# A change to a kernel

A Trainium2 kernel in raw Bass. Each change is traced through the code before it is run; then its result is given, and at the end why.

## The inputs

From the reference program:

~~~python
kernel_name = 'mk_macaron_d1_jaxref_r4_55c593'
_drawn_inputs = setup_inputs
def setup_inputs(seed: int=0):
    np.random.seed(seed)
    _w = jnp.asarray
    def _L0_attn_setup():
        import jax, jax.numpy as jnp
        import numpy as np
        B, L, D = (4, 512, 512)
        E, N, DT, DC = (1024, 16, 128, 4)
        EPS = 1e-05
        key = jax.random.key(seed)
        ks = jax.random.split(key, 12)
        s = lambda k, shape, scale: jax.random.normal(k, shape, jnp.float32) * scale
        return {'x': jax.random.normal(ks[0], (B, L, D), jnp.float32), 'norm_w': jnp.ones((D,), jnp.float32), 'W_skip': s(ks[1], (E, D), 0.02), 'W_in': s(ks[2], (E, D), 0.02), 'conv_w': s(ks[3], (E, 1, DC), 0.1), 'conv_b': jnp.zeros((E,), jnp.float32), 'Wd1': s(ks[4], (DT, E), 0.02), 'Wd2': s(ks[5], (E, DT), 0.02), 'bd2': jnp.zeros((E,), jnp.float32), 'WB': s(ks[6], (N, E), 0.02), 'WC': s(ks[7], (N, E), 0.02), 'A_log': s(ks[8], (E, N), 0.5), 'W_D': jnp.ones((E,), jnp.float32), 'W_out': s(ks[9], (D, E), 0.02)}
    _L0_attn_in = _L0_attn_setup()
    def _L0_ffn_setup():
        import jax, jax.numpy as jnp
        import numpy as np
        def _sparsify_2to4(h):
            B, S, I = h.shape
            g = h.reshape(B, S, I // 4, 4)
            a = jnp.abs(g)
            _, idx = jax.lax.top_k(a, 2)
            pos = jnp.arange(4)
            mask = (pos == idx[..., 0:1]) | (pos == idx[..., 1:2])
            return (g * mask.astype(g.dtype)).reshape(B, S, I)
        key = jax.random.key(seed)
        k1, k2, k3, k4 = jax.random.split(key, 4)
        B, S, H, I = (4, 512, 512, 2048)
        x = jax.random.normal(k1, (B, S, H), dtype=jnp.float32)
        w_gate = jax.random.normal(k2, (H, I), dtype=jnp.float32) / np.sqrt(H)
        w_up = jax.random.normal(k3, (H, I), dtype=jnp.float32) / np.sqrt(H)
        w_down = jax.random.normal(k4, (I, H), dtype=jnp.float32) / np.sqrt(I)
        return {'x': x, 'w_gate': w_gate, 'w_up': w_up, 'w_down': w_down}
    _L0_ffn_in = _L0_ffn_setup()
    _d = {'L0_attn_x': _L0_attn_in['x'], 'L0_attn_norm_w': _L0_attn_in['norm_w'], 'L0_attn_W_skip': _L0_attn_in['W_skip'], 'L0_attn_W_in': _L0_attn_in['W_in'], 'L0_attn_conv_w': _L0_attn_in['conv_w'], 'L0_attn_conv_b': _L0_attn_in['conv_b'], 'L0_attn_Wd1': _L0_attn_in['Wd1'], 'L0_attn_Wd2': _L0_attn_in['Wd2'], 'L0_attn_bd2': _L0_attn_in['bd2'], 'L0_attn_WB': _L0_attn_in['WB'], 'L0_attn_WC': _L0_attn_in['WC'], 'L0_attn_A_log': _L0_attn_in['A_log'], 'L0_attn_W_D': _L0_attn_in['W_D'], 'L0_attn_W_out': _L0_attn_in['W_out'], 'L0_ffn_w_gate': _L0_ffn_in['w_gate'], 'L0_ffn_w_up': _L0_ffn_in['w_up'], 'L0_ffn_w_down': _L0_ffn_in['w_down']}
    _x0 = _d['L0_attn_x']
    _d['L0_attn_x'] = jax.random.normal(jax.random.fold_in(jax.random.key(seed), 1), (8, 512, 512), dtype=_x0.dtype)
    del _x0
    return _d
def setup_inputs(seed=0):
    import zlib
    import numpy as np
    out = dict(_drawn_inputs(seed))
    spreads = {'L0_attn_norm_w': (1.0, 0.2),
     'L0_attn_conv_b': (0.0, 0.1),
     'L0_attn_bd2': (0.0, 0.1),
     'L0_attn_W_D': (1.0, 0.2)}
    factors = {}
    for name, (base, spread) in spreads.items():
        noise = np.random.default_rng([zlib.crc32(name.encode()), seed]).standard_normal(out[name].shape)
        drawn = base * np.exp(spread * noise) if base else spread * noise
        out[name] = jnp.asarray(drawn.astype(out[name].dtype))
    for name, factor in factors.items():
        out[name] = (out[name] * factor).astype(out[name].dtype)
    return out
~~~

## The kernel

This version passes the check below. Parts that the changes do not touch are left out, as marked.

~~~python
import numpy as np
import concourse.bass as bass
from concourse import mybir
from contextlib import ExitStack
B, L, D = 8, 512, 512
E, N, DT, DC = 1024, 16, 128, 4
I = 2048
P = 128
KD = D // P
KE = E // P
QUADS = I // (4 * P)
UNITS = N * KE
STEP = 2 * QUADS
RING = 3
SLOTS = 4
RAWS = 8
AHEAD = SLOTS - 1
EPS = 1e-05
C_NORM = 0
# ... lines 20 to 23 left out
C_WD = C_AL + KE * N
# ... lines 25 to 28 left out
START_JOBS = 2 + KE
# ... lines 30 to 32 left out
ADD_LAST = (15, 17, 18, 19)
# ... lines 34 to 42 stand in the diff
        self.reg = None
        self.start = None
        self.per = {}
    def count(self, name):
        return self.n.get(name, 0)
    def add(self, name, k=1):
        self.n[name] = self.count(name) + k
    def enter(self, reg, per):
        self.reg, self.per, self.start = reg, per, dict(self.n)
# ... lines 52 to 57 left out
    def at(self, name, value=None):
        value = self.count(name) if value is None else value
        if self.reg is None or not self.per.get(name):
            return max(value, 0)
        return self.reg * self.per[name] + value
class Body:
    def __init__(self, b, ffn1, ffn2, scan, project, norm_next, reg=None, steps=8):
        self.b, self.reg = b, reg
        self.kinds = ([("G" if ffn1 else None)] * 4 + [("F" if ffn2 else None)] * 4)[8 - steps:]
        self.scan, self.project, self.norm_next = scan, project, norm_next
        self.split = b == -1
        self.ticks = steps * STEP
        self.units = STEP * sum(k is not None for k in self.kinds)
        self.first_step = next((s for s, k in enumerate(self.kinds) if k), None)
        self.side = []
        self.at_tick = []
        for tick in range(self.ticks):
            s, q = divmod(tick, STEP)
            new = []
            if ffn2 and steps == 8 and tick in (NORM_F, NORM_F + 2):
# ... lines 78 to 98 stand in the diff
        return next(tick for tick, units in enumerate(self.units_at) if u in units)
    def row(self, offset):
        return self.b + offset if self.reg is None else self.reg + (self.b + offset)
def per_body():
    full = Body(1, True, True, True, True, True)
    per = {"product_ready": full.units + KD + START_JOBS, "side_ready": len(full.side)}
    banks = [BANK_DT, BANK_BC] + BANK_OUT + BANK_DL
    for k in range(4):
# ... lines 107 to 113 stand in the diff
    for name in ("conv_ready", "u_ready", "gated_ready"):
        per[name] = KE
# ... lines 116 to 130 stand in the diff
    f32, r32, bf16 = mybir.dt.float32, mybir.dt.float32r, mybir.dt.bfloat16
# ... lines 132 to 134 left out
    with ctx:
        def sb(name, shape, dt=f32):
            return ctx.enter_context(nc.sbuf_tensor(name, shape, dt))
# ... lines 138 to 140 left out
        x1_dram = nc.dram_tensor("x1_dram", [B, P, KD, L], f32).ap()
# ... lines 142 to 160 stand in the diff
        y = sb("y", [P, KE, L])
        delta = sb("delta", [P, KE, L])
        du = sb("du", [P, KE, L])
        Bb = [sb(f"Bb{k}", [P, L]) for k in range(2)]
        Cb = [sb(f"Cb{k}", [P, L]) for k in range(2)]
# ... lines 166 to 172 stand in the diff
        skb = [sq[:, k, :] for k in range(2)]
# ... lines 174 to 188 stand in the diff
            prologue()
# ... lines 190 to 206 left out
        def _(sp):
# ... lines 208 to 211 left out
            def load_raw(n):
                s, q = divmod(n, STEP)
                sp.dma_start(raw[n % RAWS], ffn_w[s, q // 2, q % 2]).then_inc(sem[f"raw_loaded_{n % RAWS}"], 16)
            def store_split(n):
# ... lines 216 to 221 stand in the diff
            def store_out(body):
                for k in range(2):
                    sp.wait_ge(sem[f"side_read_{k}"], w.at(f"side_read_{k}"))
                sp.dma_start(row_of(out, body, -1), F[:]).then_inc(sem["res_f_free"], 16)
                w.add("res_f_free", 16)
            def load_mam(k, src):
# ... lines 228 to 246 stand in the diff
                for tick in range(body.ticks):
# ... lines 248 to 253 stand in the diff
                                sp.wait_ge(sem["split_ready"], tick - 1)
# ... lines 255 to 257 left out
                    elif body.kinds[s]:
                        n = tick - STEP * body.first_step
# ... lines 260 to 269 stand in the diff
                    if body.project:
                        e, odd = divmod(tick - PROJECT + 2, 2)
                        if not odd and 0 <= e < KE:
                            if e < 2:
                                sp.wait_ge(sem["product_ready"], w.at("product_ready", g0))
                            else:
                                sp.wait_ge(sem["side_ready"], w.at("side_ready", s0 + body.index(("skip", e - 2)) + 1))
                            load_mam(e % 2, mam_w[e])
                        if tick == NORM_M + 2:
# ... lines 279 to 298 stand in the diff
                    k = body.index(("skip", e))
                    sp.wait_ge(sem[f"side_read_{k % 2}"], w.at(f"side_read_{k % 2}", uses[k % 2] + k // 2 + 1))
                    sp.dma_start(row_of(skip_dram, body, 1)[:, e, :], skb[e % 2]).then_inc(sem[f"skip_stored_{e % 2}"], 16)
                    w.add(f"skip_stored_{e % 2}", 16)
                e, odd = divmod(tick - PROJECT - 5, 2)
                if not odd and 0 <= e < KE:
# ... lines 305 to 311 stand in the diff
                done = w.count("product_ready")
                if body.scan:
                    if body.project:
                        sp.wait_ge(sem["side_ready"], w.at("side_ready", s0 + body.index(("skip", KE - 1)) + 1))
# ... lines 316 to 330 left out
                    sp.wait_ge(sem["bank_read_1"], w.at("bank_read_1", w.count("bank_read_1") + 2))
                    sp.dma_start(bc_dram, bcs).then_inc(sem["bc_stored"], 16)
# ... lines 333 to 335 left out
                    sp.wait_ge(sem["bc_stored"], w.at("bc_stored"))
# ... lines 337 to 342 left out
                for c in range(CHUNKS):
# ... lines 344 to 348 left out
                    if body.project:
                        if c == 0:
                            for k in range(2):
                                sp.wait_ge(sem[f"u_stored_{k}"], w.at(f"u_stored_{k}"))
                            if body.split:
                                sp.wait_ge(sem["split_ready"], body.units)
# ... lines 355 to 372 stand in the diff
            def head():
# ... lines 374 to 382 left out
            sp.wait_ge(sem["res_f_free"], w.at("res_f_free"))
            sp.wait_ge(sem["x1_stored"], w.at("x1_stored"))
# ... lines 385 to 388 left out
            sp.wait_ge(sem["bc_stored"], w.at("bc_stored"))
        @block.tensor
        def _(pe):
# ... lines 392 to 406 left out
            def side_product(pairs):
                bank = side_bank()
                for k, (lhsT, rhs) in enumerate(pairs):
                    mm = nc.tensor.matmul(bank[:], lhsT, rhs, start=(k == 0), stop=(k == len(pairs) - 1))
                mm.then_inc(sem["side_ready"], 1)
            def variance():
# ... lines 413 to 415 left out
                    pe.wait_ge(sem["squares_ready"], w.at("squares_ready"))
# ... lines 417 to 419 left out
                        mm.then_inc(sem["squares_read"], 1)
                mm.then_inc(sem["side_ready"], 1)
            def mean(x):
                side_product([(ones[:], x[:, k, :]) for k in range(KD)])
# ... lines 424 to 430 stand in the diff
                            pe.wait_ge(sem[f"side_read_{k}"], w.at(f"side_read_{k}"))
# ... lines 432 to 447 stand in the diff
                    if part == 0:
                        weights(f"mam_loaded_{e % 2}")
                        if e == 0:
                            pe.wait_ge(sem["normed_ready"], w.at("normed_ready"))
                    side_product([(wmam[e % 2][:, part + k, :], zm[:, k, :]) for k in range(KD)])
            out_read = {}
            def run(body, prev):
                for bank in range(4):
                    out_read[bank] = w.count(f"bank_read_{bank}")
                for tick in range(body.ticks):
                    s, q = divmod(tick, STEP)
                    if body.kinds[s]:
# ... lines 460 to 463 left out
                            pe.wait_ge(sem["normed_ready"], w.at("normed_ready"))
# ... lines 465 to 468 left out
                        hi, lo = wunit[q % SLOTS][:, 0], wunit[q % SLOTS][:, 1]
                        product(2 * (j % 2) + up_side, [(part[:, k, :], x[:, k, :]) for k in range(KD)
                                                        for part, x in ((hi, zhi), (hi, zlo), (lo, zhi))])
# ... lines 472 to 478 stand in the diff
                    w.add(f"bank_read_{BANK_DT}")
# ... lines 480 to 494 left out
                    pe.wait_ge(sem["x_loaded"], w.at("x_loaded"))
# ... lines 496 to 528 left out
                pe.wait_ge(sem["const_ready"], 1)
                w.add("x_loaded", 16)
                pe.wait_ge(sem["x_loaded"], w.at("x_loaded"))
# ... lines 532 to 538 left out
        def _(act):
            w = Walk()
            def squares(src, mean_at, half):
                if half == 0:
                    k = mean_at % 2
                    act.wait_ge(sem["normed_ready"], w.at("normed_ready"))
                    act.wait_ge(sem[f"side_read_{k}"], w.at(f"side_read_{k}", mean_at // 2 + 1))
                else:
                    w.add("squares_read")
                    act.wait_ge(sem["squares_read"], w.at("squares_read"))
                nc.scalar.activation(sq[:], src[:, 2 * half:2 * half + 2, :], ACT.Square).then_inc(sem["squares_ready"], 1)
            def root(var_at):
# ... lines 551 to 562 stand in the diff
            def split_high(n):
                act.wait_ge(sem[f"raw_loaded_{n % RAWS}"], 16 * (n // RAWS + 1))
                if n >= SLOTS:
# ... lines 566 to 577 stand in the diff
                n, e = divmod(u, KE)
                act.wait_ge(sem["state_ready"], w.at("state_ready", u0 + u - RING + 1))
                nc.scalar.activation(decay[u % RING][:], delta[:, e, :], ACT.Exp, scale=aneg[:, e, n:n + 1]).then_inc(sem["decay_ready"], 1)
            def run(body, prev):
# ... lines 582 to 584 left out
                    act.wait_ge(sem["delta_ready"], w.at("delta_ready"))
# ... lines 586 to 593 stand in the diff
                    act.wait_ge(sem[f"skip_stored_{e % 2}"], w.at(f"skip_stored_{e % 2}", k0 + 16 * (e // 2)))
                    nc.scalar.activation(skb[e % 2], side[k % 2][:], ACT.Silu).then_inc(sem[f"side_read_{k % 2}"], 1)
                def silu_u(e):
                    act.wait_ge(sem["conv_ready"], w.at("conv_ready", c0 + e + 1))
                    nc.scalar.activation(cv[e % 2][:], cv[e % 2][:], ACT.Silu).then_inc(sem["u_ready"], 1)
# ... lines 599 to 622 left out
                for tick in range(body.ticks + 1):
                    s, q = divmod(tick, STEP)
                    done = (s, q // 2 - 1) if q else (s - 1, 3)
                    done = done if q % 2 == 0 and tick and body.kinds[done[0]] else None
# ... lines 627 to 634 stand in the diff
                        project(tick)
# ... lines 636 to 645 left out
                    for u in units[2:]:
# ... lines 647 to 652 stand in the diff
                            act.wait_ge(sem["side_read_0"], w.at("side_read_0", (k + 2) // 2))
                            act.wait_ge(sem["side_read_1"], w.at("side_read_1", (k + 1) // 2))
                        act.wait_ge(sem["x1_stored"], w.at("x1_stored"))
                        act.dma_start(H[:], row_of(x1_dram, body, 0)).then_inc(sem["x1_loaded"], 16)
# ... lines 657 to 672 left out
                if body.scan:
                    act.wait_ge(sem["weighted_ready"], w.at("weighted_ready"))
# ... lines 675 to 680 stand in the diff
                    nc.scalar.activation(dts[:], main[BANK_DT][:], ACT.Copy).then_inc(sem[f"bank_read_{BANK_DT}"], 1)
# ... lines 682 to 703 left out
                act.wait_ge(sem["bc_stored"], w.at("bc_stored"))
# ... lines 705 to 710 left out
                act.wait_ge(sem["side_ready"], w.at("side_ready", w.count("side_ready")))
# ... lines 712 to 757 left out
        def _(dve):
# ... lines 759 to 763 left out
            def centre(k, at, x):
                dve.wait_ge(sem["side_ready"], w.at("side_ready", at + 1))
                nc.vector.tensor_tensor(zm[:], x[:], side[k][:].unsqueeze(1).broadcast_to([P, KD, L]),
                                        ALU.subtract).then_inc(sem[f"side_read_{k}"], 1)
            def add_eps(k, at):
                dve.wait_ge(sem["side_ready"], w.at("side_ready", at + 1))
# ... lines 770 to 778 left out
                nc.vector.tensor_tensor(zlo[:], zm[:], zhi[:], ALU.subtract).then_inc(sem["normed_ready"], 1)
                w.add("normed_ready")
            def split_low(n):
                dve.wait_ge(sem["high_ready"], n + 1)
                nc.vector.tensor_tensor(wunit[n % SLOTS][:, 1], raw[n % RAWS], wunit[n % SLOTS][:, 0],
                                        ALU.subtract).then_inc(sem["split_ready"], 1)
            def rms_eps(k, at):
                dve.wait_ge(sem["side_ready"], w.at("side_ready", at + 1))
# ... lines 787 to 792 left out
                last.then_inc(sem["normed_ready"], 1)
                w.add("normed_ready")
            def pair(s, j):
                gate, up_bank = 2 * (j % 2), 2 * (j % 2) + 1
                w.add("product_ready", 2)
# ... lines 798 to 804 stand in the diff
                w.add("magnitude_ready", 4)
                dve.wait_ge(sem["magnitude_ready"], w.at("magnitude_ready"))
                dve.wait_ge(sem["hidden_ready"], w.at("hidden_ready"))
# ... lines 808 to 812 left out
                    ins.then_inc(sem["quad_compared"], 1)
                    w.add("quad_compared")
                    dve.wait_ge(sem["quad_compared"], w.at("quad_compared"))
# ... lines 816 to 822 left out
            def select(s, members):
# ... lines 824 to 833 stand in the diff
# ... lines 834 to 840 left out
                if (q, part) == (3, 0):
# ... lines 842 to 852 stand in the diff
                dve.wait_ge(sem["side_ready"], w.at("side_ready", k + 1))
                nc.vector.scalar_tensor_tensor(dst[:, t, :], side[k % 2][:], 0.5, src[:, t, :],
                                               ALU.mult, ALU.add).then_inc(sem[f"side_read_{k % 2}"], 1)
            def convolve(body, s0, e, c0, v0):
# ... lines 857 to 863 stand in the diff
                    ins = nc.vector.scalar_tensor_tensor(c[:], x[:, k:k + L], tap(k), c[:], ALU.mult, ALU.add)
                    if k < DC - 1:
                        own(ins)
                ins.then_inc(sem["conv_ready"], 1)
# ... lines 868 to 891 left out
                    dve.wait_ge(sem["x1_loaded"], w.at("x1_loaded"))
# ... lines 893 to 916 left out
            def run(body, prev):
# ... lines 918 to 927 left out
                for tick in range(body.ticks + 1):
# ... lines 929 to 932 left out
                    if tick:
                        for key in body.at_tick[tick - 1]:
                            if key[0] == "down":
# ... lines 936 to 944 stand in the diff
                        mean_at, var_at = norms["F"]
                        if tick == NORM_F + 1:
                            centre(mean_at % 2, mean_at, H)
# ... lines 948 to 970 left out
                    sparse = s and body.kinds[s - 1]
                    if sparse:
# ... lines 973 to 980 stand in the diff
                    times_c(u0, UNITS - 1)
# ... lines 982 to 987 left out
            def tail(body, s0, c0, v0, norms):
# ... lines 989 to 995 stand in the diff
# ... lines 996 to 1013 left out
                if body.project:
# ... lines 1015 to 1018 left out
                    for half in range(2):
# ... lines 1020 to 1027 left out
                            dve.wait_ge(sem["product_ready"], bc_done)
# ... lines 1029 to 1035 stand in the diff
            def head(x):
# ... lines 1037 to 1042 left out
                inverse()
# ... lines 1044 to 1052 stand in the diff
                head(G)
# ... lines 1054 to 1059 left out
        def _(pool):
# ... lines 1061 to 1079 left out
            def run(body, prev):
# ... lines 1081 to 1087 left out
                for u in range(UNITS - RING, UNITS):
                    sum_states(u0, u)
# ... lines 1090 to 1099 stand in the diff
def kernel(L0_attn_x, L0_attn_norm_w, L0_attn_W_skip, L0_attn_W_in, L0_attn_conv_w, L0_attn_conv_b, L0_attn_Wd1,
# ... lines 1101 to 1108 left out
    down = a(L0_ffn_w_down).reshape(QUADS, P, 4, KD, P).transpose(0, 3, 1, 2, 4)
# ... lines 1110 to 1128 left out
~~~

## The check

Each version is built for the chip and then run in the instruction-level simulator with its race detector on. The run must end, and the outputs must be finite and agree with the reference within bounds. A version can fail by a data race, a semaphore race, a deadlock, NaN or inf, wrong values, a read of memory that it has not written, or a refusal by the build. The simulator fills memory that was never written with NaN and refuses most reads of bytes that still belong to an earlier tile.

## Change 1, to the kernel above

~~~diff
--- before.py
+++ after.py
@@ -34,9 +34,9 @@
 SQUARES_G, ROOT_G = 11, 14
 NORM_F = 3 * STEP
 FINISH_F = 4 * STEP
-NORM_M = 5 * STEP
-LOAD_H = 6 * STEP + 2
-PROJECT = 5 * STEP + 6
+NORM_M = 5 * STEP + 1
+LOAD_H = 6 * STEP + 4
+PROJECT = NORM_M + 6
 class Walk:
     def __init__(self):
         self.n = {}
@@ -78,21 +78,27 @@
                 new.append(("mean" if tick == NORM_F else "var", "F"))
             if project and tick in (NORM_M, NORM_M + 2):
                 new.append(("mean" if tick == NORM_M else "var", "M"))
-            if q >= 4 and s > 0 and self.kinds[s - 1]:
-                new.append(("down", s - 1, q - 4))
+            for ds, t in ((s - 1, q - 5), (s - 2, q + 3)):
+                if 0 <= t < KD and ds >= 0 and self.kinds[ds]:
+                    new.append(("down", ds, t))
             if project and 0 <= tick - PROJECT < 2 * KE:
                 e, skip = divmod(tick - PROJECT, 2)
                 new.append(("skip" if skip else "in", e))
             self.at_tick.append(new)
             self.side += new
-        passes = [(3 * KD if self.kinds[tick // STEP] else 2 * KD) + 4 * KD * len(self.at_tick[tick]) for tick in range(self.ticks)]
+        passes = [(3 * KD if self.kinds[tick // STEP] else 2 * KD) + sum(3 * KD if key[0] == "down" else 4 * KD for key in self.at_tick[tick])
+                  for tick in range(self.ticks)]
         self.lead = LEAD if scan else 0
         ends = [self.lead + (UNITS - LEAD) * sum(passes[:tick + 1]) // sum(passes) if scan else 0 for tick in range(self.ticks)]
         self.units_at = [range(a, b) for a, b in zip([self.lead] + ends, ends)]
+        if self.kinds[-1]:
+            self.side.append(("down", steps - 2, KD - 1))
         if norm_next:
             self.side += [("mean", "G"), ("var", "G")]
         if self.kinds[-1]:
             self.side += [("down", steps - 1, t) for t in range(KD)]
+    def down_tick(self, s, t):
+        return STEP * (s + 1) + 5 + t
     def index(self, key):
         return self.side.index(key)
     def tick_of(self, u):
@@ -107,7 +113,7 @@
         per[f"bank_read_{k}"] = full.units // 4 + banks.count(k)
     for k in range(2):
         per[f"side_read_{k}"] = len(full.side) // 2
-    per.update({"magnitude_ready": 32, "quad_compared": 8, "hidden_ready": 8, "squares_ready": 6, "squares_read": 3,
+    per.update({"magnitude_ready": 32, "quad_compared": 8, "selected_ready": 16, "hidden_high_ready": 16, "hidden_ready": 16, "squares_ready": 6, "squares_read": 3,
                 "root_ready": 3, "normed_ready": 3, "dve_step": 1 + 3 + 2 * 2 + 8 * 2 + KE * (DC - 1), "log_step": 4})
     for name in ("decay_ready", "input_ready", "state_ready", "weighted_ready", "sum_ready"):
         per[name] = UNITS
@@ -116,15 +122,15 @@
     per.update({"log_ready": 2, "delta_ready": 2, "du_ready": 2, "first_term_ready": CHUNKS, "gated_used": CHUNKS - 1})
     for k in range(SLOTS):
         per[f"unit_loaded_{k}"] = 16 * full.units // SLOTS
-    for t in range(KD):
-        per[f"down_loaded_{t}"] = 16 * 8
+    for k in range(2):
+        per[f"down_loaded_{k}"] = 16 * 8 * KD // 2
     for k in range(2):
         per[f"mam_loaded_{k}"] = 16 * ((KE + CHUNKS) // 2 + (k == 0))
         per[f"bc_loaded_{k}"] = 32 * N // 2
         per[f"u_stored_{k}"] = per[f"skip_stored_{k}"] = 16 * KE // 2
     for c in range(CHUNKS):
         per[f"y_loaded_{c}"] = 16
-    per.update({"bc_stored": 16, "x_loaded": 16, "x1_loaded": 16, "x1_stored": 16, "res_f_free": 16,
+    per.update({"bc_stored": 16, "x_loaded": 16, "residual_loaded": 16, "x1_loaded": 16, "x1_stored": 16, "res_f_free": 16,
                 "u_loaded_0": 16, "u_loaded_1": 16, "skip_loaded": 16})
     return per
 def build(nc, x_in, ffn_w, down_w, mam_w, out_w, wdt_in, wbc_in, wd2_in, small_in, out):
@@ -142,19 +148,23 @@
         skip_dram = nc.dram_tensor("skip_dram", [B, P, KE, L], f32).ap()
         u_dram = nc.dram_tensor("u_dram", [P, KE, L], f32).ap()
         hl_dram = nc.dram_tensor("hl_dram", [QUADS, 4, 2, P, 2, KD, P], f32).ap()
+        hl_down_dram = nc.dram_tensor("hl_down_dram", [QUADS, KD, P, 2, 4, P], f32).ap()
         wunit = [sb(f"wunit{k}", [P, 2, KD, P], r32) for k in range(SLOTS)]
-        wdown = [sb(f"wdown{t}", [P, 4, P]) for t in range(KD)]
+        wdown = [sb(f"wdown{k}", [P, 2, 4, P], r32) for k in range(2)]
         wmam = [sb(f"wmam{k}", [P, KE, P]) for k in range(2)]
         wbc = sb("wbc", [P, KE, 2 * N])
         wd2 = sb("wd2", [P, E])
         small = sb("small", [P, SMALL])
         aneg = sb("aneg", [P, KE, N])
         ones = sb("ones", [P, P])
-        G, H, F = (sb(name, [P, KD, L]) for name in ("res_g", "res_h", "res_f"))
+        G, H = (sb(name, [P, KD, L]) for name in ("res_g", "res_h"))
+        F = G
         zhi = sb("zhi", [P, KD, L], r32)
         zlo = sb("zlo", [P, KD, L], r32)
         zm = sb("zm", [P, KD, L])
-        h = [sb(f"h{k}", [P, 4, L]) for k in range(2)]
+        hraw = sb("hraw", [P, 5, L])
+        hhi = sb("hhi", [P, 4, L], r32)
+        hlo = sb("hlo", [P, 4, L], r32)
         ab = sb("ab", [P, 4, L])
         cmp = sb("cmp", [P, 6, L], bf16)
         wins = sb("wins", [P, 4, L], bf16)
@@ -166,7 +176,7 @@
         db = [sb(f"db{k}", [P, L]) for k in range(RING)]
         hs = [sb(f"hs{k}", [P, L]) for k in range(2)]
         pr = [sb(f"pr{k}", [P, L]) for k in range(RING)]
-        up = [sb(f"up{k}", [P, DC - 1 + L]) for k in range(2)]
+        up = sb("up", [P, DC - 1 + L])
         cv = [sb(f"cv{k}", [P, L]) for k in range(2)]
         sq = sb("sq", [P, 2, L])
         rt, rs = sq[:, 0, :], sq[:, 1, :]
@@ -174,15 +184,19 @@
         raw = [y[:, k, :].rearrange("p (k m) -> p k m", k=KD) for k in range(RAWS)]
         bcs = pr[0][0:2 * N, :]
         dts = hs[0]
-        soft = h[0]
+        soft = hraw[:, 0:4, :]
+        raw_down = [delta[:, k, :].rearrange("p (j d) -> p j d", j=4) for k in range(4)]
         main = [pb(f"main{k}") for k in range(4)]
         side = [pb(f"side{k}") for k in range(2)]
         decay = [pb("decay0"), pb("decay1"), sb("decay2", [P, L])]
         sem = {name: ctx.enter_context(nc.semaphore(name)) for name in
                ["params_loaded", "const_ready", "aneg_ready", "high_ready", "split_ready", *PER,
-                *(f"raw_loaded_{k}" for k in range(RAWS)), *(f"split_stored_{k}" for k in range(SLOTS))]}
+                "down_high_ready", "down_split_ready", *(f"raw_down_loaded_{k}" for k in range(4)),
+                *(f"down_stored_{k}" for k in range(2)), *(f"raw_loaded_{k}" for k in range(RAWS)), *(f"split_stored_{k}" for k in range(SLOTS))]}
         PARAMS = 3
         block = ctx.enter_context(nc.Block())
+        def member(s, j):
+            return hraw[:, 4 if j == 0 and s % 2 else j, :]
         def row_of(dram, body, offset):
             return dram[bass.ds(body.row(offset), 1)].rearrange("o p k t -> (o p) k t")
         def batches(eng, walk, run, prologue, epilogue):
@@ -216,6 +230,13 @@
                 s, q = divmod(n, STEP)
                 sp.wait_ge(sem["split_ready"], n + 1)
                 sp.dma_start(hl_dram[s, q // 2, q % 2], wunit[n % SLOTS][:].bitcast(f32)).then_inc(sem[f"split_stored_{n % SLOTS}"], 16)
+            def load_raw_down(d):
+                s, t = divmod(d, KD)
+                sp.dma_start(raw_down[d % 4], down_w[s, t]).then_inc(sem[f"raw_down_loaded_{d % 4}"], 16)
+            def store_down(d):
+                s, t = divmod(d, KD)
+                sp.wait_ge(sem["down_split_ready"], d + 1)
+                sp.dma_start(hl_down_dram[s, t], wdown[t % 2][:].bitcast(f32)).then_inc(sem[f"down_stored_{t % 2}"], 16)
             def load_bc(n):
                 for dst, row in ((Bb[n % 2], n), (Cb[n % 2], N + n)):
                     sp.dma_start(dst[:], bc_dram[row:row + 1, :].broadcast_to([P, L])).then_inc(sem[f"bc_loaded_{n % 2}"], 16)
@@ -228,19 +249,18 @@
                 sp.dma_start(wmam[k][:], src).then_inc(sem[f"mam_loaded_{k}"], 16)
             def run(body, prev):
                 g0, s0, u0 = w.count("product_ready"), w.count("side_ready"), w.count("weighted_ready")
-                n0, c0 = w.count("normed_ready"), w.count("u_ready")
+                c0 = w.count("u_ready")
                 uses = {k: w.count(f"side_read_{k}") for k in range(2)}
-                b1 = w.count("bank_read_1")
                 def spread(n):
                     sp.wait_ge(sem["weighted_ready"], w.at("weighted_ready", u0 + KE * (n - 1)))
                     load_bc(n)
                 def load_down(s, t):
-                    if body.kinds[s]:
-                        if s and body.kinds[s - 1]:
-                            sp.wait_ge(sem["side_ready"], w.at("side_ready", s0 + body.index(("down", s - 1, t)) + 1))
-                        else:
-                            sp.wait_ge(sem["side_ready"], w.at("side_ready", s0))
-                        sp.dma_start(wdown[t][:], down_w[s % 4, t]).then_inc(sem[f"down_loaded_{t}"], 16)
+                    before = ("down", s, t - 2) if t >= 2 else ("down", s - 1, t + 2)
+                    if before in body.side:
+                        sp.wait_ge(sem["side_ready"], w.at("side_ready", s0 + body.index(before) + 1))
+                    else:
+                        sp.wait_ge(sem["side_ready"], w.at("side_ready", s0))
+                    sp.dma_start(wdown[t % 2][:].bitcast(f32), hl_down_dram[s % 4, t]).then_inc(sem[f"down_loaded_{t % 2}"], 16)
                 for n in range(2, N if body.scan else 0):
                     if KE * (n - 1) < body.lead:
                         spread(n)
@@ -248,6 +268,11 @@
                     s, q = divmod(tick, STEP)
                     if tick == 1 and prev and prev.kinds[-1] == "F":
                         store_out(prev)
+                    if tick == 4 and prev and body.kinds[0] == "G":
+                        if w.count("res_f_free"):
+                            sp.wait_ge(sem["res_f_free"], w.at("res_f_free"))
+                        sp.wait_ge(sem["x1_stored"], w.at("x1_stored"))
+                        sp.dma_start(G[:], row_of(x_in, body, 1)).then_inc(sem["residual_loaded"], 16)
                     if body.split and body.kinds[s]:
                         if tick + RAWS - 2 < body.units:
                             if tick >= 2:
@@ -260,10 +285,17 @@
                         if n + AHEAD < body.units:
                             sp.wait_ge(sem["product_ready"], w.at("product_ready", g0 + n))
                             load_unit(n + AHEAD)
-                    if q >= 5:
-                        load_down(s, q - 5)
-                    if q == 0 and s:
-                        load_down(s - 1, KD - 1)
+                    for ds in range(max(s - 2, 0), s + 1):
+                        for t in range(KD if body.kinds[ds] else 0):
+                            at = body.down_tick(ds, t)
+                            if body.split:
+                                d = KD * ds + t
+                                if tick == at:
+                                    store_down(d)
+                                    if d + 4 < QUADS * KD:
+                                        load_raw_down(d + 4)
+                            elif tick == (at - 1 if t >= 2 else at - 4):
+                                load_down(ds, t)
                     for n in range(2, N if body.scan else 0):
                         if KE * (n - 1) >= body.lead and tick == body.tick_of(KE * (n - 1)) + 1:
                             spread(n)
@@ -279,20 +311,14 @@
                             sp.wait_ge(sem["side_ready"], w.at("side_ready", s0 + body.index(("mean", "M")) + 1))
                             sp.dma_start(row_of(x1_dram, body, 1), G[:]).then_inc(sem["x1_stored"], 16)
                             w.add("x1_stored", 16)
-                        if tick == PROJECT + 2 and body.norm_next:
-                            sp.wait_ge(sem["x1_stored"], w.at("x1_stored"))
-                            sp.wait_ge(sem["normed_ready"], w.at("normed_ready", n0 + (body.kinds[-1] is not None) + 1))
-                            sp.dma_start(G[:], row_of(x_in, body, 2)).then_inc(sem["x_loaded"], 16)
-                            w.add("x_loaded", 16)
                         store_tiles(body, tick, s0, c0, uses)
-                load_down(len(body.kinds) - 1, KD - 1)
                 w.add("product_ready", body.units)
                 w.add("weighted_ready", UNITS if body.scan else 0)
                 if body.project:
                     for tick in range(body.ticks, PROJECT + 2 * KE + 6):
                         store_tiles(body, tick, s0, c0, uses)
                     w.add("u_ready", KE)
-                tail(body, s0, u0, b1, uses)
+                tail(body, s0, load_down)
             def store_tiles(body, tick, s0, c0, uses):
                 e, odd = divmod(tick - PROJECT - 3, 2)
                 if not odd and 0 <= e < KE:
@@ -305,7 +331,18 @@
                     sp.wait_ge(sem["u_ready"], w.at("u_ready", c0 + e + 1))
                     sp.dma_start(u_dram[:, e, :], cv[e % 2][:]).then_inc(sem[f"u_stored_{e % 2}"], 16)
                     w.add(f"u_stored_{e % 2}", 16)
-            def tail(body, s0, u0, b1, uses):
+            def tail(body, s0, load_down):
+                if body.norm_next:
+                    sp.wait_ge(sem["side_ready"], w.at("side_ready", s0 + body.index(("skip", KE - 1)) + 1))
+                    sp.dma_start(zm[:], row_of(x_in, body, 2)).then_inc(sem["x_loaded"], 16)
+                    w.add("x_loaded", 16)
+                if body.split:
+                    for k in range(2):
+                        sp.wait_ge(sem[f"down_stored_{k}"], 16 * QUADS * KD // 2)
+                last = len(body.kinds) - 1
+                if body.kinds[last]:
+                    load_down(last, 0)
+                    load_down(last, 1)
                 if body.project:
                     sp.wait_ge(sem["side_ready"], w.at("side_ready", s0 + body.index(("skip", KE - 2)) + 1))
                     load_mam(0, wdt_in)
@@ -355,18 +392,22 @@
                         sp.dma_start(y[:, 2 * c:2 * c + 2, :], u_dram[:, 2 * c:2 * c + 2, :]).then_inc(sem[f"y_loaded_{c}"], 16)
                     if body.scan and c + 2 < CHUNKS:
                         load_mam((c + 1) % 2, out_w[c + 2])
+                if body.kinds[last]:
+                    load_down(last, 2)
+                    load_down(last, 3)
                 for k in range(2):
                     w.add(f"side_read_{k}", len(body.side) // 2)
                 w.add("side_ready", len(body.side))
                 w.add("normed_ready", ((body.kinds[-1] is not None) if len(body.kinds) == 8 else 0) + body.project + body.norm_next)
             def prologue():
-                w.add("res_f_free", 16)
                 for dst, src in ((small[:], small_in), (wbc[:], wbc_in), (wd2[:], wd2_in)):
                     sp.dma_start(dst, src).then_inc(sem["params_loaded"], 16)
                 sp.dma_start(G[:], x_in[0]).then_inc(sem["x_loaded"], 16)
                 w.add("x_loaded", 16)
                 for n in range(RAWS - 2):
                     load_raw(n)
+                for d in range(4):
+                    load_raw_down(d)
                 for n in range(2):
                     store_split(n)
                 head()
@@ -424,7 +465,7 @@
             def weights(name):
                 w.add(name, 16)
                 pe.wait_ge(sem[name], w.at(name))
-            def run_side(key):
+            def run_side(key, split=False):
                 if key[0] == "mean":
                     if key[1] == "M":
                         for k in range(2):
@@ -432,16 +473,20 @@
                     if key[1] == "F":
                         for bank in BANK_OUT:
                             pe.wait_ge(sem[f"bank_read_{bank}"], w.at(f"bank_read_{bank}", out_read[bank]))
-                    mean({"M": G, "F": H, "G": G}[key[1]])
+                    mean({"M": G, "F": H, "G": zm}[key[1]])
                 elif key[0] == "var":
                     variance()
                 elif key[0] == "down":
                     _, s, t = key
                     if t == 0:
-                        w.add("hidden_ready")
+                        w.add("hidden_ready", 2)
                         pe.wait_ge(sem["hidden_ready"], w.at("hidden_ready"))
-                    weights(f"down_loaded_{t}")
-                    side_product([(wdown[t][:, j, :], h[s % 2][:, j, :]) for j in range(4)])
+                    if split:
+                        pe.wait_ge(sem["down_split_ready"], KD * s + t + 1)
+                    else:
+                        weights(f"down_loaded_{t % 2}")
+                    hi, lo = wdown[t % 2][:, 0], wdown[t % 2][:, 1]
+                    side_product([(part[:, j, :], x[:, j, :]) for j in range(4) for part, x in ((hi, hhi), (hi, hlo), (lo, hhi))])
                 else:
                     e = key[1]
                     part = 0 if key[0] == "in" else KD
@@ -472,7 +517,9 @@
                     if body.project and tick == PROJECT:
                         w.add("normed_ready")
                     for key in body.at_tick[tick]:
-                        run_side(key)
+                        run_side(key, body.split)
+                if body.kinds[-1]:
+                    run_side(("down", len(body.kinds) - 2, KD - 1))
                 if body.project:
                     weights("mam_loaded_0")
                     pe.wait_ge(sem[f"bank_read_{BANK_DT}"], w.at(f"bank_read_{BANK_DT}"))
@@ -551,12 +598,14 @@
                 k = var_at % 2
                 act.wait_ge(sem[f"side_read_{k}"], w.at(f"side_read_{k}", var_at // 2 + 1))
                 nc.scalar.activation(rt, rt, ACT.Sqrt).then_inc(sem["root_ready"], 1)
-            def silu(s, j):
+            def silu(s, j, before):
                 gate, up_bank = 2 * (j % 2), 2 * (j % 2) + 1
                 w.add("product_ready")
                 act.wait_ge(sem["product_ready"], w.at("product_ready"))
-                act.wait_ge(sem[f"bank_read_{up_bank}"], w.at(f"bank_read_{up_bank}"))
-                nc.scalar.activation(h[s % 2][:, j, :], main[gate][:], ACT.Silu).then_inc(sem[f"bank_read_{gate}"], 1)
+                if j in (1, 2) and before:
+                    w.add("hidden_ready")
+                    act.wait_ge(sem["hidden_ready"], w.at("hidden_ready"))
+                nc.scalar.activation(member(s, j), main[gate][:], ACT.Silu).then_inc(sem[f"bank_read_{gate}"], 1)
                 w.add(f"bank_read_{gate}")
                 w.add("product_ready")
                 w.add(f"bank_read_{up_bank}")
@@ -566,12 +615,26 @@
                     act.wait_ge(sem["product_ready"], n - SLOTS + 1)
                     act.wait_ge(sem[f"split_stored_{n % SLOTS}"], 16 * (n // SLOTS))
                 nc.scalar.activation(wunit[n % SLOTS][:, 0], raw[n % RAWS], ACT.Copy).then_inc(sem["high_ready"], 1)
+            def hidden_high(s, members, free):
+                w.add("selected_ready")
+                act.wait_ge(sem["selected_ready"], w.at("selected_ready"))
+                act.wait_ge(sem["side_ready"], w.at("side_ready", free))
+                for j in members:
+                    last = nc.scalar.activation(hhi[:, j, :], member(s, j), ACT.Copy)
+                last.then_inc(sem["hidden_high_ready"], 1)
+            def split_down_high(d, s0, body):
+                s, t = divmod(d, KD)
+                act.wait_ge(sem[f"raw_down_loaded_{d % 4}"], 16 * (d // 4 + 1))
+                if d >= 2:
+                    act.wait_ge(sem["side_ready"], s0 + body.index(("down", *divmod(d - 2, KD))) + 1)
+                    act.wait_ge(sem[f"down_stored_{d % 2}"], 16 * (d // 2))
+                nc.scalar.activation(wdown[d % 2][:, 0], raw_down[d % 4], ACT.Copy).then_inc(sem["down_high_ready"], 1)
             def magnitude(s, j):
                 up_bank = 2 * (j % 2) + 1
                 act.wait_ge(sem[f"bank_read_{up_bank}"], w.at(f"bank_read_{up_bank}"))
                 if j == 0:
                     act.wait_ge(sem["quad_compared"], w.at("quad_compared"))
-                nc.scalar.activation(ab[:, j, :], h[s % 2][:, j, :], ACT.Abs).then_inc(sem["magnitude_ready"], 1)
+                nc.scalar.activation(ab[:, j, :], member(s, j), ACT.Abs).then_inc(sem["magnitude_ready"], 1)
                 if j == 3:
                     w.add("quad_compared")
             def unit(u0, u):
@@ -586,8 +649,8 @@
                 def copy_in(e):
                     k = s0 + body.index(("in", e))
                     act.wait_ge(sem["side_ready"], w.at("side_ready", k + 1))
-                    act.wait_ge(sem["conv_ready"], w.at("conv_ready", c0 + e - 1))
-                    nc.scalar.activation(up[e % 2][:, DC - 1:], side[k % 2][:], ACT.Copy).then_inc(sem[f"side_read_{k % 2}"], 1)
+                    act.wait_ge(sem["conv_ready"], w.at("conv_ready", c0 + e))
+                    nc.scalar.activation(up[:, DC - 1:], side[k % 2][:], ACT.Copy).then_inc(sem[f"side_read_{k % 2}"], 1)
                 def silu_skip(e):
                     k = s0 + body.index(("skip", e))
                     act.wait_ge(sem["side_ready"], w.at("side_ready", k + 1))
@@ -627,8 +690,12 @@
                     units = body.units_at[tick] if tick < body.ticks else range(0)
                     for u in units[:2]:
                         unit(u0, u)
+                    sparse = s and body.kinds[s - 1]
+                    free = s0 + body.index(("down", s - 2, KD - 1)) + 1 if s >= 2 and body.kinds[s - 2] else s0
+                    if sparse and q == 4:
+                        hidden_high(s - 1, (2, 3), free)
                     if done:
-                        silu(*done)
+                        silu(*done, done[0] and body.kinds[done[0] - 1])
                     if body.split and tick + AHEAD < body.units:
                         split_high(tick + AHEAD)
                     if body.project:
@@ -647,6 +714,12 @@
                         unit(u0, u)
                     if done:
                         magnitude(*done)
+                    if sparse and q == 3:
+                        hidden_high(s - 1, (0, 1), free)
+                    if body.split:
+                        for d in range(QUADS * KD):
+                            if tick == body.down_tick(*divmod(d, KD)) - 1:
+                                split_down_high(d, s0, body)
                     if body.scan and tick == LOAD_H:
                         if body.kinds[-1]:
                             k = s0 + body.index(("down", 4, KD - 1))
@@ -675,6 +748,12 @@
                     act.wait_ge(sem["skip_stored_0"], w.at("skip_stored_0", k0))
                     act.wait_ge(sem["skip_stored_1"], w.at("skip_stored_1", k0))
                     act.dma_start(delta[:], row_of(skip_dram, body, 0)).then_inc(sem["skip_loaded"], 16)
+                last = len(body.kinds) - 1
+                if body.kinds[last]:
+                    for members in ((0, 1), (2, 3)):
+                        hidden_high(last, members, s0 + body.index(("down", last - 1, KD - 1)) + 1)
+                    w.add("hidden_ready", 2)
+                    act.wait_ge(sem["hidden_ready"], w.at("hidden_ready"))
                 if body.project:
                     w.add("product_ready")
                     act.wait_ge(sem["product_ready"], w.at("product_ready"))
@@ -798,7 +877,7 @@
                 w.add(f"bank_read_{gate}")
                 dve.wait_ge(sem["product_ready"], w.at("product_ready"))
                 dve.wait_ge(sem[f"bank_read_{gate}"], w.at(f"bank_read_{gate}"))
-                nc.vector.tensor_tensor(h[s % 2][:, j, :], main[up_bank][:], h[s % 2][:, j, :],
+                nc.vector.tensor_tensor(member(s, j), main[up_bank][:], member(s, j),
                                         ALU.mult).then_inc(sem[f"bank_read_{up_bank}"], 1)
                 w.add(f"bank_read_{up_bank}")
             def magnitudes():
@@ -824,10 +903,19 @@
                 tests = ((ALU.is_ge, 2.0), (ALU.is_ge, 1.0), (ALU.is_ge, 0.0), (ALU.is_le, 1.0))
                 for i in members:
                     op, least = tests[i]
-                    ins = nc.vector.scalar_tensor_tensor(h[s % 2][:, i, :], wins[:, i, :], least, h[s % 2][:, i, :], op, ALU.mult)
-                    if i == 3:
-                        ins.then_inc(sem["hidden_ready"], 1)
-                        w.add("hidden_ready")
+                    last = nc.vector.scalar_tensor_tensor(member(s, i), wins[:, i, :], least, member(s, i), op, ALU.mult)
+                last.then_inc(sem["selected_ready"], 1)
+            def hidden_low(s, members):
+                w.add("hidden_high_ready")
+                dve.wait_ge(sem["hidden_high_ready"], w.at("hidden_high_ready"))
+                for i in members:
+                    last = nc.vector.tensor_tensor(hlo[:, i, :], member(s, i), hhi[:, i, :], ALU.subtract)
+                last.then_inc(sem["hidden_ready"], 1)
+                w.add("hidden_ready")
+            def split_down_low(d):
+                dve.wait_ge(sem["down_high_ready"], d + 1)
+                nc.vector.tensor_tensor(wdown[d % 2][:, 1], raw_down[d % 4], wdown[d % 2][:, 0],
+                                        ALU.subtract).then_inc(sem["down_split_ready"], 1)
             def sparsify(s, q, part):
                 if (q, part) == (1, 0):
                     magnitudes()
@@ -842,11 +930,20 @@
                     select(s - 1, (0, 1))
                 if (q, part) == (3, 1):
                     select(s - 1, (2, 3))
+                if (q, part) == (4, 0):
+                    hidden_low(s - 1, (0, 1))
+                if (q, part) == (4, 1):
+                    hidden_low(s - 1, (2, 3))
             def add_down(body, s0, s, t):
                 k = s0 + body.index(("down", s, t))
                 src, dst = (G, G) if body.kinds[s] == "G" else (H if s % 4 == 0 else F, F)
-                if s == 4 or (len(body.kinds) == 4 and s == 0):
-                    dve.wait_ge(sem["res_f_free"], w.at("res_f_free"))
+                if body.kinds[s] == "G" and s + t == 0 and not body.split:
+                    w.add("residual_loaded", 16)
+                    dve.wait_ge(sem["residual_loaded"], w.at("residual_loaded"))
+                if body.kinds[s] == "F" and s % 4 == 0:
+                    if w.count("res_f_free"):
+                        dve.wait_ge(sem["res_f_free"], w.at("res_f_free"))
+                    dve.wait_ge(sem["x1_stored"], w.at("x1_stored"))
                 if s % 4:
                     before = s0 + body.index(("down", s - 1, t))
                     dve.wait_ge(sem[f"side_read_{before % 2}"], w.at(f"side_read_{before % 2}", before // 2 + 1))
@@ -857,7 +954,7 @@
                 k = s0 + body.index(("in", e))
                 dve.wait_ge(sem[f"side_read_{k % 2}"], w.at(f"side_read_{k % 2}", k // 2 + 1))
                 dve.wait_ge(sem[f"u_stored_{e % 2}"], w.at(f"u_stored_{e % 2}", v0 + 16 * (e // 2)))
-                c, x = cv[e % 2], up[e % 2]
+                c, x = cv[e % 2], up
                 tap = lambda k: small[:, C_CW + e * DC + k:C_CW + e * DC + k + 1]
                 own(nc.vector.tensor_scalar(c[:], x[:, 0:L], tap(0), small[:, C_CB + e:C_CB + e + 1], ALU.mult, ALU.add))
                 for k in range(1, DC):
@@ -936,9 +1033,6 @@
                                 add_down(body, s0, key[1], key[2])
                     if tick == body.ticks:
                         break
-                    done = (s, q // 2 - 1) if q else (s - 1, 3)
-                    if q % 2 == 0 and tick and body.kinds[done[0]]:
-                        pair(*done)
                     if body.split and tick + AHEAD < body.units:
                         split_low(tick + AHEAD)
                     if "F" in norms:
@@ -973,8 +1067,17 @@
                         sparsify(s, q, 0)
                     for u in units[1:2]:
                         run_unit(u0, u)
+                    done = (s, q // 2 - 1) if q else (s - 1, 3)
+                    if q % 2 == 0 and tick and body.kinds[done[0]]:
+                        pair(*done)
                     if sparse:
                         sparsify(s, q, 1)
+                    if body.split:
+                        for d in range(QUADS * KD):
+                            if tick == body.down_tick(*divmod(d, KD)) - 1:
+                                split_down_low(d)
+                    if body.project and tick == NORM_M + 2:
+                        w.add("x1_stored", 16)
                     for u in units[2:]:
                         run_unit(u0, u)
                 if body.scan:
@@ -989,7 +1092,8 @@
                 s = len(body.kinds) - 1
                 if body.kinds[s]:
                     pair(s, 3)
-                    for q in range(1, 4):
+                    add_down(body, s0, s - 1, KD - 1)
+                    for q in range(1, 5):
                         for part in range(2):
                             sparsify(s + 1, q, part)
                 if body.scan:
@@ -1029,7 +1133,7 @@
                         nc.vector.tensor_tensor(du[:, es, :], delta[:, es, :], du[:, es, :], ALU.mult).then_inc(sem["du_ready"], 1)
                         if half == 0 and body.norm_next:
                             mean_at, _ = norms["G"]
-                            centre(mean_at % 2, mean_at, G)
+                            centre(mean_at % 2, mean_at, zm)
                 w.add("side_ready", len(body.side))
                 for k in range(2):
                     w.add(f"side_read_{k}", len(body.side) // 2)
@@ -1044,9 +1148,8 @@
                 scale()
                 split_input()
             def prologue():
-                w.add("res_f_free", 16)
                 dve.wait_ge(sem["params_loaded"], 16 * PARAMS)
-                dve.wait_ge(sem["const_ready"], 3)
+                dve.wait_ge(sem["const_ready"], 2)
                 dve.wait_ge(sem["x_loaded"], 16)
                 for n in range(AHEAD):
                     split_low(n)
@@ -1090,10 +1193,8 @@
                 for name in ("state_ready", "weighted_ready", "sum_ready"):
                     w.add(name, UNITS)
             def prologue():
-                nc.gpsimd.memset(F[:, 0, 0:1], 0.0).then_inc(sem["res_f_free"], 16)
                 nc.gpsimd.memset(ones[:], 1.0 / D).then_inc(sem["const_ready"], 1)
-                for k in range(2):
-                    nc.gpsimd.memset(up[k][:, 0:DC - 1], 0.0).then_inc(sem["const_ready"], 1)
+                nc.gpsimd.memset(up[:, 0:DC - 1], 0.0).then_inc(sem["const_ready"], 1)
             batches(pool, w, run, prologue, lambda prev: None)
 def _tiles(v):
     return v.reshape(-1, P).T
~~~

### Trace

1. Hunks in order.
- Constants: `NORM_M` 41, `LOAD_H` 52, `PROJECT` 47 (STEP = 2*QUADS = 8).
- `Body`: down product t of step s moves to tick 8(s+1)+5+t, so t=3 falls at q=0 two steps on; `("down", steps-2, KD-1)` is appended to `side`.
- `per_body`: new `selected_ready`, `hidden_high_ready`, `hidden_ready` 16 each; `down_loaded_k` becomes two; `residual_loaded` is new.
- Buffers: `wdown` becomes two hi/lo r32 slots; `F = G`; `h` becomes `hraw` (5 members), `hhi`, `hlo`; one `up`; `raw_down` aliases `delta`; `hl_down_dram` is new.
- SP: raw down loads, split stores, `load_down` from `hl_down_dram`, residual load into G at tick 4, next input into `zm` in the tail.
- PE: 12-matmul down products, mean over `zm`, `hidden_ready` counted by 2.
- ACT: `silu` waits `hidden_ready`; `hidden_high`, `split_down_high`.
- DVE: `selected_ready`, `hidden_low`, `split_down_low`, `pair` moved later, `add_down` waits changed.
- Pool: F memset gone, one `up` memset.

2. Space. Gone: F 8 KiB, h 16 KiB, one `up` of about 2 KiB. Added: hraw 10, hhi 8, hlo 8 KiB. `wdown` stays 4*2 = 2*4 = 8 KiB. Net is about zero.

3. Side count. Downs (s,t) with t<3 land in step s+1, t=3 at step s+2 q=0. For eight live steps, (6,3) would need step 8, so it is appended, and the four of step 7 follow: 32 in all, as before. PE runs `run_side(("down", len(body.kinds) - 2, KD - 1))` after the ticks, in the same order as `side`. Parity of the two side banks holds.

4. Do F and G collide? Down (3,3) is at tick 40, mean M at 41, the x1 store at 43 behind `side_ready` of that mean. The first F add is for down (4,0), issued at tick 45 and added by DVE at 46. `add_down` there waits `x1_stored`, and DVE did `w.add("x1_stored", 16)` at tick `NORM_M + 2` = 43. So the first F write follows the store. The next residual load at tick 4 waits `res_f_free` (added by `store_out` at tick 1) and `x1_stored`, and the first G add waits `residual_loaded`. These printed orders close the alias; centring of M is in unprinted lines.

5. Down weights in the split body. d=0: `raw_down_loaded_0` ≥ 16, high into wdown[0], low after `down_high_ready` ≥ 1, PE after `down_split_ready` ≥ 1, store at tick 13. d=2 reuses wdown[0]: ACT waits `side_ready` of down d=0 and `down_stored_0` ≥ 16. d=15: slot 1, side of d=13, `down_stored_1` ≥ 112, which is the seven earlier stores. Raw slot d%4 is refilled only after `down_split_ready` ≥ d+1. Later loads from `hl_down_dram` follow the SP tail wait of 16*16//2 = 128 per slot. Sound.

6. hhi/hlo reuse. `hidden_high(s-1, …)` waits `side_ready` for down (s-2,3), the last reader of both; `hidden_low` follows it by `hidden_high_ready`. Each ACT call adds one to `selected_ready`: two per step, matching two `select` calls. Ordered.

7. hraw reuse is guarded in `silu`:
`if j in (1, 2) and before: w.add("hidden_ready"); act.wait_ge(sem["hidden_ready"], w.at("hidden_ready"))`.
Member 0 alternates between hraw[0] and hraw[4], but members 1 to 3 are single. silu(s,1) overwrites hraw[:,1], which `hidden_low(s-1,(0,1))` reads. Is the awaited value the right one in every body?

8. Count `hidden_ready` for the split body, whose kinds are four G and four None. DVE: `sparse = s and body.kinds[s - 1]` holds for s = 1..4, so `hidden_low` runs twice per step: 8 increments. PE: `w.add("hidden_ready", 2)` at t=0 of four steps: 8. ACT: silu(0,·) has before = 0, none; silu at s = 1, 2, 3 adds two each: 6. At s = 4 the kind is None, so no silu runs and hidden step 3 is never counted. The catch-up `w.add("hidden_ready", 2)` sits under `if body.kinds[last]:`, and kinds[7] is None here. ACT therefore leaves with 6 against a true 8.

9. Could an unprinted ACT line add the two? The hunk introduces ACT's counting of `hidden_ready`, and the per-body count went from 8 to 16; an unchanged line that counted it would have had to change too. The printed adds stand.

10. Next body, row 1's G steps. s=0 adds nothing. At tick 12 (s=1, q=4) done = (1,1): the ACT count becomes 7 and it waits for ≥ 7. The semaphore already reads 8 from the split body, so the wait passes at once; hidden_low(0,(0,1)) would bring it to 9, the value that was needed.

11. Does something else order that write? Just before it, ACT runs hidden_high(0,(2,3)), waiting `selected_ready` for select(0,(2,3)), which DVE issues at (3,1). DVE's hidden_low(0,(0,1)) comes after, at (4,0), so this wait does not cover it. `product_ready` for product 2*(4+1)+1 = 11 depends on PE at tick 10, which needs bank releases from earlier steps and its loaded weights, not hidden data; the first down product that waits for hidden data is at tick 13. The `unit` calls precede, and wait for `state_ready` of older units. So ACT's write of hraw[:,1] and DVE's read `member(s, i)` in `hidden_low` have no order. The Trainium skill's architecture overview states that engines run in parallel and synchronise only by semaphores, unsynchronised access being a real hazard.

12. silu(1,2) at tick 14 waits for 8, also already met, where 10 was needed. If this second body also has no ffn2 (its row would be −1, though the call is unprinted), the shortfall grows to 4. Full bodies add 14 + 2 = 16 = per, so the lag never heals, and the end wait in ACT is weak as well. Being too low, it cannot hang.

13. Remaining places. Const count: two increments, DVE waits 2, PE waits 1 on `ones`, first issued. `up` single: copy_in(e) waits `conv_ready` c0+e, i.e. convolve e-1 finished. `zm` reload waits the last skip product. `LOAD_H` waits both side_read parities through down (4,3), added at DVE tick 49. Tail `load_down(last, 2)` waits down (last,0), whose own weight was loaded earlier: no cycle.

14. Weighing: buffers, down-weight pipeline and aliases hold as printed. The stale `hidden_ready` target in ACT from the second body onward leaves a write of hraw[:,1] unordered with a DVE read, on every schedule as far as ordering goes; wrong values are only possible, by timing. The forecast is a data race found by the detector.

Verdict before the run: it fails with a data race (chance of passing: 6 in 100).

### Result

The version deadlocked.

~~~text
DeadlockException: Deadlock detected!
simulate(): machine quiescent with 9 timeline(s) still parked — deadlock:
  Core 0: DVE waits for ACT, ACT waits for DVE.
  The program has branches, so an instruction said to be still to come may never run.
  Core 0: DVE is stuck at I-14126 (TensorTensor, kernel.py:862): high_ready (Sem103) is 15 and must be >= 16. ACT I-10254 (Activation, kernel.py:617) would add 1, but comes 2 instructions after I-10250, where ACT is stuck; 16 more instructions would add to it.
  Core 0: ACT is stuck at I-10250 (Activation, kernel.py:608): hidden_ready (Sem117) is 0 and must be >= 1. DVE I-14129 (TensorTensor, kernel.py:912) would add 1, but comes 2 instructions after I-14126, where DVE is stuck; 79 more instructions would add to it.
  Core 0: PL is stuck at I-22136 (EventSemaphore, just before kernel.py:1174): du_ready (Sem134) is 0 and must be >= 1. DVE I-14435 (TensorTensor, kernel.py:1133) would add 1, but comes 193 instructions after I-14126, where DVE is stuck; 9 more instructions would add to it.
  Core 0: SP is stuck at I-123 (DMACopy, kernel.py:232): split_ready (Sem104) is 15 and must be >= 16. DVE I-14126 (TensorTensor, kernel.py:862) would add 1, but DVE is stuck at it; 16 more instructions would add to it.
  Core 0: PE is stuck at I-2282 (EventSemaphore, just before kernel.py:451): hid
~~~

## Trying a fix

The message gives a cycle in the split body at tick 12. DVE is in `split_low(15)` and needs `high_ready` 16 where it has 15. ACT is in `silu(1, 1)` and needs `hidden_ready` 1 where it is 0. `hidden_low(0, (0, 1))` follows `split_low` in DVE's tick, and `split_high(15)` follows `silu` in ACT's. The new wait in `silu` set this off. SP's 15 of 16 and the PE line, which is cut, are consequences. A repair has to let ACT serve all that DVE may await before `sparsify(s, 4, 0)`. So member 1's `silu` goes behind `split_high` and `project`, matching the later `pair`; the other members, whose waits need nothing from that tick, stay. The same wait also has the short count of steps 8 to 12 of the trace: the split body's last two increments must be counted.

~~~diff
--- before.py
+++ after.py
@@ -695,5 +695,5 @@
                     if sparse and q == 4:
                         hidden_high(s - 1, (2, 3), free)
-                    if done:
+                    if done and done[1] != 1:
                         silu(*done, done[0] and body.kinds[done[0] - 1])
                     if body.split and tick + AHEAD < body.units:
@@ -711,4 +711,6 @@
                             if tick == (FINISH_F if which == "F" else PROJECT):
                                 w.add("normed_ready")
+                    if done and done[1] == 1:
+                        silu(*done, done[0] and body.kinds[done[0] - 1])
                     for u in units[2:]:
                         unit(u0, u)
@@ -755,4 +757,6 @@
                     w.add("hidden_ready", 2)
                     act.wait_ge(sem["hidden_ready"], w.at("hidden_ready"))
+                elif body.units:
+                    w.add("hidden_ready", 2)
                 if body.project:
                     w.add("product_ready")
~~~

ACT now gives `high_ready` 16 before it waits for `hidden_ready`, so DVE reaches `hidden_low`. `split_high(15)` needs only products and stores of earlier ticks. ACT leaves the split body with 8 counted, so row 1 waits for 9 and 10. No buffer grows. The risk is an order in the left-out norm and projection lines, or another fault in the G and F alias or the tail that the deadlock hid. A pass is somewhat more likely than not. Chance of passing: 62 in 100.

The patched version passed the check.

The run confirms that the deadlock is gone and that the patched version passes in the simulator; it was not run on a chip. It cures the cycle and counts all 8 increments, though the move of `silu` and the added count were not run apart. Moving `silu` behind `project` rests on left-out lines, applies to full bodies too, and frees member 1's gate bank later in ACT's order. The forecast's "needs only products and stores of earlier ticks" is false: `split_high(15)` also waits for `raw_loaded_7`.

## Why change 1 failed

Two in-order engines deadlock when each waits for an increment that the other has placed behind its own wait. The order follows from the code's waits and from the Trainium skill's PSUM page, where ScalarE and VectorE queues are strict FIFO. Before change 1 there was no `hidden_low`, and `silu` waited only for products and for the up bank's `bank_read`. A chip would hang too.

The second rule: an increment left out of a walk's count in one body makes the later at-least waits of that walk on that semaphore ask for too little, until the count is made up. Such a wait leaves a data race only where nothing else gives the order.

The trace in hindsight. Steps 7 to 12 examined the wait `act.wait_ge(sem["hidden_ready"], w.at("hidden_ready"))` only for whether its value was high enough. They never asked what the incrementing engine must pass first. No step visited DVE's unmoved `split_low(tick + AHEAD)` against ACT's `split_high(tick + AHEAD)`, printed after the `silu`. Writing both engines' order at tick 12 in the split body shows the two waits crossing.

Step 12's "cannot hang" held for the low count, yet a correctly valued wait hangs before it, so step 14 ranked the race too early.

The recount in step 8 stands. The deadlock came first, so no run reached the race. The patched version counts the missing two under `elif body.units:`.

To carry over. When a change adds a wait on one in-order engine for another engine's increment, list both engines' instructions around the wait and the increment, and check that nothing ahead of the increment waits, directly or through another engine, for something behind the new wait.
